# A change to a kernel

A Trainium2 kernel in raw Bass. Each change is traced through the code before it is run; then its result is given, and at the end why.

## The inputs

From the reference program:

~~~python
kernel_name = 'mk_vit_tower_d1_tok_img256_r4_82d0b5'
~~~

The reference program's inputs, by name, type and shape:

~~~text
x: float32 [128, 64, 75, 3]
L0_tok_A: float32 [75, 75]
L0_tok_W0: float32 [3, 128]
L0_tok_b0: float32 [128]
L0_tok_g0: float32 [128]
L0_tok_be0: float32 [128]
L0_tok_m0: float32 [128]
L0_tok_v0: float32 [128]
L0_tok_W1: float32 [128, 128]
L0_tok_b1: float32 [128]
L0_tok_g1: float32 [128]
L0_tok_be1: float32 [128]
L0_tok_m1: float32 [128]
L0_tok_v1: float32 [128]
L0_tok_W2: float32 [128, 64]
L0_tok_b2: float32 [64]
L0_tok_g2: float32 [64]
L0_tok_be2: float32 [64]
L0_tok_m2: float32 [64]
L0_tok_v2: float32 [64]
L0_attn_Wq: float32 [64, 64]
L0_attn_Wk: float32 [64, 64]
L0_attn_Wv: float32 [64, 64]
L0_attn_Wo: float32 [64, 64]
L0_ffn_Wg: float32 [64, 8]
L0_ffn_bg: float32 [8]
L0_ffn_W1: float32 [8, 64, 256]
L0_ffn_b1: float32 [8, 256]
L0_ffn_W2: float32 [8, 256, 64]
L0_ffn_b2: float32 [8, 64]
~~~

## The kernel

This version passes the check below. Parts that the changes do not touch are left out, as marked.

~~~python
from contextlib import ExitStack
import numpy as np
import concourse.bass as bass
from concourse import mybir
F32 = mybir.dt.float32
F16 = mybir.dt.float16
U32 = mybir.dt.uint32
ALU = mybir.AluOpType
ACT = mybir.ActivationFunctionType
X = mybir.AxisListType.X
P = 128
EPS = 1e-5
B, T, V, CIN = 128, 64, 75, 3
C = 128
D = 64
E, H = 8, 256
TOKENS = B * T
FRAMES = 5
BLOCK = 125
BLOCKS = FRAMES * V // BLOCK
GROUP = FRAMES * V
GROUPS = 8
HALF = GROUPS // 2 * FRAMES
STEP = 2 * HALF
ITERS = -(-TOKENS // STEP)
PADDED = ITERS * STEP
XCOLS = 2 * CIN * HALF
XLOADS = 10
YROWS = 4 * CIN + 2
# ... lines 30 to 37 left out
AWAY = [0, 3]
NEAR = [s for s in range(GROUPS) if s not in AWAY]
TAKEN = {4: 0, 7: 3}
PBUF = 4
HBUF = 4
TINY = 2.0 ** -60
SLACK = 1.001
TILE = 128
QUAD = 4
# ... lines 47 to 52 stand in the diff
ACT_HIGH = [e for e in range(CHUNKS) if e not in DVE_HIGH]
XTOP = 2.0 ** 10
def build(nc, dram, out):
    ctx = ExitStack()
    with ctx:
        def sb(name, shape, dt=F32):
            return ctx.enter_context(nc.sbuf_tensor(name, shape, dt))
        def sem(name):
            return ctx.enter_context(nc.semaphore(name))
        bank = [ctx.enter_context(nc.psum_tensor(f"bank{n}", [P, 512], F32)) for n in range(8)]
        xs = sb("xs", [P, PADDED * CIN])
        hbar = sb("hbar", [P, PADDED])
        ident = sb("ident", [P, P])
        ident16 = sb("ident16", [P, P], F16)
        causal = sb("causal", [P, P])
# ... lines 68 to 70 left out
        w0t = sb("w0t", [P, CIN])
# ... lines 72 to 81 left out
        wg = sb("wg", [D + 1, E])
# ... lines 83 to 110 left out
        w2s = sb("w2s", [P, D])
# ... lines 112 to 114 left out
        bias2 = sb("bias2", [P, D])
        mqk = sb("mqk", [D, D])
        nvo = sb("nvo", [D, D])
# ... lines 118 to 129 left out
        at = 0
        def again(cols, rows=P):
            nonlocal at
            view = xs[0:rows, at:at + cols]
            at += cols
# ... lines 135 to 158 stand in the diff
        egap = again(TILES)
        prob = again(2 * TILES)
        den = again(TILES)
        hit = again(TILES * E)
        wd = again(TILES * E)
        wds = again(TILES * E)
        w1hi = again(E * H // 2).bitcast(F16)
        w1lo = again(E * H // 2).bitcast(F16)
# ... lines 167 to 179 stand in the diff
        s_chain = sem("s_chain")
        s_stat = sem("s_stat")
        s_top = sem("s_top")
        s_asplit = sem("s_asplit")
# ... lines 184 to 210 left out
        away_h1 = sem("away_h1")
        away_q = sem("away_q")
        away_free = sem("away_free")
        hbar_done = sem("hbar_done")
# ... lines 215 to 220 stand in the diff
        b_xt = sem("b_xt")
        b_xtc = sem("b_xtc")
        b_s = sem("b_s")
        b_vo = sem("b_vo")
        b_sc = sem("b_sc")
        b_voc = sem("b_voc")
        b_lg = sem("b_lg")
# ... lines 228 to 233 stand in the diff
        b_x2h = sem("b_x2h")
        b_x2l = sem("b_x2l")
        b_gate = sem("b_gate")
        b_top = sem("b_top")
        s_onerow = sem("s_onerow")
        c_gap = sem("c_gap")
        c_exp = sem("c_exp")
        c_dve = sem("c_dve")
        c_wd = sem("c_wd")
        s_wstat = sem("s_wstat")
# ... lines 244 to 259 left out
        def alone(eng, semaphore, value):
            eng.wait_ge(semaphore, value)
            eng.sem_inc(s_alone, 1)
# ... lines 263 to 266 left out
        SMALL = [(ident, "ident"), (at32, "at"), (a32, "a"), (w0t, "w0t"), (bn0, "bn0"), (bn1, "bn1"), (w1, "w1")]
        LATE = [(causal, "causal"), (iota8, "iota8"), (w2, "w2"), (wq, "wq"), (wk, "wk"), (wv, "wv"), (wot, "wot"),
                (wg, "wg"), (eb1, "eb1"), (ew2, "ew2"), (eb2, "eb2")]
        @block.sync
        def _(sp):
# ... lines 272 to 275 left out
            per = PADDED * CIN // XLOADS
# ... lines 277 to 283 left out
            for b in range(BLOCKS):
                for row, rows, node, frame in SPANS[b]:
                    c0 = ABASE[b] + frame * V
                    for dst, src in ((ablkhi, ahi), (ablklo, alo)):
                        sp.dma_start(dst[row:row + rows, c0:c0 + V], src[node:node + rows, :]).then_inc(s_ablk, 16)
            def load_y(half):
                for k, part in enumerate((yhi, yhi, ylo, ylo)):
                    sp.dma_start(yt[CIN * k:CIN * k + CIN, half * HALF * V:(half + 1) * HALF * V],
                                 part[half * CIN * HALF:(half + 1) * CIN * HALF, :]).then_inc(yt_in[half], 16)
# ... lines 293 to 295 left out
            with sp.Fori(0, ITERS - 1) as i:
# ... lines 297 to 301 left out
            with sp.Fori(0, QUADS) as j:
                for h in range(2):
                    sp.wait_ge(o_done, 2 * j + h + 1)
                    src = ofin[:, h * 2 * D:(h + 1) * 2 * D].rearrange("p (t d) -> p t d", t=2)
                    sp.dma_start(out[bass.ds(j * QUAD + 2 * h, 2), :, :].rearrange("t p d -> p t d"), src)\
                      .then_inc(o_out[h], 16)
            sp.wait_ge(o_out[0], 16 + 16 * QUADS)
            sp.wait_ge(o_out[1], 16 + 16 * QUADS)
        @block.gpsimd
        def _(pool):
            pool.wait_ge(s_stat, 1)
            pool.partition_all_reduce(top[:, :], stat[:, :], P, bass.bass_isa.ReduceOp.max).then_inc(s_top, 1)
# ... lines 314 to 316 left out
            def p_low_part(G, s):
                pool.wait_ge(p_copied, 2 * G + 2)
                pool.tensor_tensor(ptlo[:, s % PBUF, :], pt[:, s % PBUF, :], pthi[:, s % PBUF, :], ALU.subtract)\
                    .then_inc(p_low, 1)
            p_low_part(0, 0)
            def body(i, first=False, last=False, more_x=True):
                for s in range(GROUPS):
                    if not (last and s + 1 >= GROUPS):
                        p_low_part(i * GROUPS + s + 1, s + 1)
                    if s - 2 in AWAY:
                        k = AWAY.index(s - 2)
                        pool.wait_ge(away_h1, i * len(AWAY) + k + 1)
                        if not first:
                            pool.wait_ge(away_free, (i - 1) * len(AWAY) + k + 1)
                        pool.tensor_tensor(qaway[:, k, :], h1away[:, :], abar[:, :, :].rearrange("p f u -> p (f u)"),
                                           ALU.mult).then_inc(away_q, 1)
                    if s == 2 and more_x:
                        pool.wait_ge(y_mm, i + 2)
                        pool.tensor_copy(xcur[:, :], xs[0:V, bass.ds(i * XCOLS + 2 * XCOLS, XCOLS)])\
                            .then_inc(xcur_in, 1)
            body(0, first=True)
            with pool.Fori(1, ITERS - 2) as i:
                body(i)
            body(ITERS - 2, more_x=False)
# ... lines 341 to 346 stand in the diff
                act.wait_ge(y_mm, i + 1)
                act.activation(yhi[:, :], bank[6][0:XCOLS, 0:V], ACT.Copy, scale=cols["sx"][0:XCOLS, :])\
                   .then_inc(y_hi_done, 1)
            def h0_high(G, s):
                act.wait_ge(l0_done, G + 1)
                act.activation(h0hi[:, s % HBUF, :], bank[s % 2][0:BLOCK, 0:BLOCKS * C], ACT.Relu).then_inc(hi_done, 1)
            def p_copy(G, s):
                act.wait_ge(a_done, G + 1)
                for dst in (pt, pthi):
                    act.activation(dst[:, s % PBUF, :], bank[2 + s % 2][:, 0:GROUP], ACT.Copy, scale=PSCALE)\
# ... lines 357 to 365 left out
            def body(i, first=False, last=False):
                for s in range(GROUPS):
                    G = i * GROUPS + s
                    if not (last and s + 3 >= GROUPS):
                        h0_high(G + 3, s + 3)
                    if not (last and s + 1 >= GROUPS):
                        if not (first and s + 1 < PBUF):
                            act.wait_ge(w1_done, G + 2 - PBUF)
                        p_copy(G + 1, s + 1)
                    if s - 1 in AWAY:
                        k = i * len(AWAY) + AWAY.index(s - 1)
                        act.wait_ge(w1_done, G)
                        if not (first and s - 1 == AWAY[0]):
                            act.wait_ge(away_q, k)
                        act.activation(h1away[:, :], bank[4 + (s - 1) % 2][:, 0:GROUP], ACT.Relu, bias=cols["beta1"])\
                           .then_inc(away_h1, 1)
                    if s == 0 and not last:
                        act.wait_ge(yt_in[0], 64 * (i + 1))
                        act.wait_ge(yt_in[1], 64 * (i + 1))
                        y_high(i + 1)
            body(0, first=True)
            with act.Fori(1, ITERS - 1) as i:
# ... lines 388 to 410 stand in the diff
                act.wait_ge(w_t, k + 1)
                if k >= 2:
                    act.wait_ge(b2_done, k - 1)
                act.activation(wdt[:, (k % 2) * TILE:(k % 2 + 1) * TILE], bank[k % 2][0:E * E, 0:TILE], ACT.Copy)\
                   .then_inc(w_tc, 1)
            act.activation(egap, den, ACT.Gelu)
            buf = lambda e: slice(e % SPARE * QTOK, (e % SPARE + 1) * QTOK)
            def gelu_of(n, e):
                act.wait_ge(z_done, n + 1)
                act.wait_ge(g_lo, n + 1)
                act.activation(gelu[:, buf(e)], bank[e % SPARE][:, :], ACT.Gelu, scale=cols["isz"],
                               bias=eb1[:, e:e + 1]).then_inc(z_act, 1)
            def gelu_high(n, e):
                act.wait_ge(z_act, SPARE + n + 1)
                act.wait_ge(y_prod, n + 1)
                act.activation(ghi[:, buf(e)], gelu[:, buf(e)], ACT.Copy, scale=cols["sg"]).then_inc(g_hi, 1)
            with act.Fori(0, QUADS) as j:
# ... lines 428 to 433 left out
        def _(v):
            links = [0]
            def link(ins):
                links[0] += 1
                ins.then_inc(s_chain, 1)
# ... lines 439 to 441 left out
            v.memset(ablkhi[:, :], 0.0).then_inc(s_asplit, 1)
            v.memset(ablklo[:, :], 0.0).then_inc(s_asplit, 1)
            v.sem_inc(y_used, 2)
# ... lines 445 to 453 stand in the diff
            link(v.memset(stat[:, :], 0.0))
            v.wait_ge(s_par, 16 * (len(SMALL) + 2))
            link(v.tensor_copy(ident16[:, :], ident[:, :]))
            link(v.tensor_reduce(stat[0:V, 1:2], a32[:, :], X, ALU.add, apply_absolute_value=True))
            for k, var in ((0, bn0[:, 4:5]), (1, bn1[:, 4:5])):
                link(v.tensor_scalar(vareps[:, k:k + 1], var, EPS, None, ALU.add))
            link(v.tensor_scalar(vareps[:, 2:2 + C], bn1row[:, 4, :], EPS, None, ALU.add))
            v.tensor_scalar(vareps[:, 2 + C:], bn2row[:, 4, :], EPS, None, ALU.add).then_inc(s_var, 1)
            v.wait_ge(s_root, 1)
            link(v.reciprocal(root[:, :], root[:, :]))
            link(v.scalar_tensor_tensor(newton[:, :], root[:, :], -0.5, root[:, :], ALU.mult, ALU.mult))
            link(v.tensor_tensor(newton[:, :], newton[:, :], vareps[:, :], ALU.mult))
            link(v.scalar_tensor_tensor(root[:, :], newton[:, :], 1.5, root[:, :], ALU.add, ALU.mult))
            def batchnorm(b, inverse, gain, beta):
                link(v.tensor_tensor(gain, inverse, b[1], ALU.mult))
                if beta is not None:
                    link(v.tensor_tensor(beta, b[0], b[3], ALU.subtract))
                    link(v.tensor_tensor(beta, beta, gain, ALU.mult))
                    link(v.tensor_tensor(beta, beta, b[2], ALU.add))
# ... lines 473 to 475 left out
            batchnorm([bn2row[:, k, :] for k in range(5)], root[:, 2 + C:], g2row[:, :], bias2[:, :])
            link(v.tensor_tensor(w1s[:, :], w1[:, :], g1row[:, :], ALU.mult))
            link(v.tensor_reduce(stat[:, 2:3], w1s[:, :], X, ALU.max, apply_absolute_value=True))
            link(v.tensor_scalar(w4[:, 0:CIN], w0t[:, :], c["g0"], None, ALU.mult))
            link(v.tensor_reduce(c["wsum"], w4[:, 0:CIN], X, ALU.add, apply_absolute_value=True))
            link(v.tensor_reduce(c["absb"], c["beta0"], X, ALU.add, apply_absolute_value=True))
            link(v.tensor_copy(stat[:, 3:4], c["wsum"]))
            link(v.tensor_copy(stat[:, 4:5], c["absb"]))
            per = PADDED * CIN // XLOADS
# ... lines 485 to 490 left out
            def power_of_two(dst, src):
                link(v.tensor_scalar(dst, src, TINY, None, ALU.max))
                link(v.tensor_single_scalar(dst.bitcast(U32), dst.bitcast(U32), 0x7F800000, ALU.bitwise_and))
            power_of_two(c["pra"], top[:, 1:2])
            link(v.reciprocal(c["ipra"], c["pra"]))
# ... lines 496 to 498 left out
            v.tensor_tensor(alo[:, :], ascaled[:, :], ahi[:, :], ALU.subtract).then_inc(s_asplit, 1)
# ... lines 500 to 541 left out
            v.sem_inc(s_set, 1)
            def y_low(i):
                v.wait_ge(y_hi_done, i + 1)
                v.scalar_tensor_tensor(ylo[:, :], bank[6][0:XCOLS, 0:V], c["sx"][0:XCOLS, :], yhi[:, :],
                                       ALU.mult, ALU.subtract).then_inc(y_split, 1)
            def h0_low(G, s):
                v.wait_ge(hi_done, G + 1)
                v.scalar_tensor_tensor(h0lo[:, s % HBUF, :], bank[s % 2][0:BLOCK, 0:BLOCKS * C], 0.0, h0hi[:, s % HBUF, :],
                                       ALU.max, ALU.subtract).then_inc(split_done, 1)
# ... lines 551 to 562 left out
            def sum_h1(i, s):
                frames = hbar[:, bass.ds(i * STEP + s * FRAMES, FRAMES)]
                if s in AWAY:
                    v.wait_ge(away_q, i * len(AWAY) + AWAY.index(s) + 1)
                    src, done = qaway[:, AWAY.index(s), :], away_free
                else:
                    v.wait_ge(q_done, i * len(NEAR) + NEAR.index(s) + 1)
                    src, done = q[:, NEAR.index(s) % 2, :], q_free
                v.tensor_reduce(frames, src.rearrange("p (f u) -> p f u", u=V), X, ALU.add).then_inc(done, 1)
            def body(i, first=False, last=False):
                for s in range(GROUPS):
                    back1 = (i - 1, GROUPS - 1) if s == 0 else (i, s - 1)
                    back2 = (i - 1, s + GROUPS - 2) if s < 2 else (i, s - 2)
                    if not (last and s + 3 >= GROUPS):
                        h0_low(i * GROUPS + s + 3, s + 3)
                    if back2[1] in NEAR and not (first and s < 2):
                        sum_h1(*back2)
                    if s == 0 and not last:
                        y_low(i + 1)
                    if s in TAKEN:
                        sum_h1(i, TAKEN[s])
                    if back1[1] in NEAR and not (first and s == 0):
                        weigh_h1(*back1)
            body(0, first=True)
            with v.Fori(1, ITERS - 1) as i:
                body(i)
            body(ITERS - 1, last=True)
# ... lines 590 to 593 left out
            link(v.tensor_tensor(w2s[:, :], w2[:, :], g2row[:, :], ALU.mult))
            link(v.tensor_reduce(c["absum"], abar[:, 0, :], X, ALU.add))
# ... lines 596 to 598 left out
            v.wait_ge(away_free, ITERS * len(AWAY))
            for s in AWAY:
                away = hbar[:, :].rearrange("p (i f) -> p i f", f=STEP)[:, :, s * FRAMES:(s + 1) * FRAMES]
                v.tensor_scalar(away, away, c["tmp"], None, ALU.subtract).then_inc(hbar_done, 1)
            v.wait_ge(s_mmset, 1)
            link(v.tensor_tensor(bias2[:, :], bias2[:, :], bank[7][:, 0:D], ALU.add))
            link(v.tensor_copy(mqk[:, :], bank[7][0:D, D:2 * D]))
            link(v.tensor_copy(nvo[:, :], bank[7][0:D, 2 * D:3 * D]))
            v.sem_inc(s_ready, 1)
            v.memset(xn2q[D:D + 1, :], 1.0).then_inc(s_onerow, 1)
            v.wait_ge(s_onerow, 1)
# ... lines 610 to 613 left out
            for w, hi, lo, k, p, scale in ((ew1, w1hi, w1lo, 0, "p1", "s1"), (ew2, w2hi, w2lo, 1, "p2", "s2")):
                power_of_two(c[p], wtop[:, k:k + 1])
                link(v.reciprocal(c[scale], c[p]))
                link(v.tensor_scalar(c[scale], c[scale], HTOP, None, ALU.mult))
                link(v.tensor_scalar(w[:, :], w[:, :], c[scale], None, ALU.mult))
                link(v.tensor_copy(hi, w[:, :]))
                link(v.tensor_tensor(lo, w[:, :], hi, ALU.subtract))
            link(v.tensor_scalar(c["isz"], c["p1"], 1.0 / (HTOP * XTOP), None, ALU.mult))
            link(v.scalar_tensor_tensor(c["gb"], wtop[:, 0:1], float(D) * 1.01, wtop[:, 2:3], ALU.mult, ALU.add))
            power_of_two(c["pg"], c["gb"])
            link(v.reciprocal(c["sg"], c["pg"]))
# ... lines 625 to 707 stand in the diff
                ins.then_inc(c_dve, 1)
                v.wait_ge(c_dve, n[0])
            pair = best.rearrange("p (t k) -> p t k", k=2)
            v.tensor_tensor(gap, pair[:, :, 1], pair[:, :, 0], ALU.subtract).then_inc(c_gap, 1)
            v.wait_ge(c_exp, 1)
            step(v.tensor_scalar(den, egap, 1.0, None, ALU.add))
            step(v.reciprocal(prob[:, 0:TILES], den))
# ... lines 715 to 717 left out
            expert = iota8[:, :].unsqueeze(1).broadcast_to([P, TILES, E])
            chosen = which.rearrange("p (t k) -> p t k", k=2)
            for k, dst in enumerate((wd3, hit3)):
                step(v.tensor_tensor(dst, expert, chosen[:, :, k:k + 1].broadcast_to([P, TILES, E]), ALU.is_equal))
                step(v.tensor_tensor(dst, dst, prob[:, k * TILES:(k + 1) * TILES].unsqueeze(2)
                                     .broadcast_to([P, TILES, E]), ALU.mult))
            step(v.tensor_tensor(wd, wd, hit, ALU.add))
            v.sem_inc(c_wd, 1)
            for k in range(TILES // E):
                v.wait_ge(b2_done, k + 1)
                part = h2all[:, k * E * D:(k + 1) * E * D]
                v.tensor_tensor(part, part, bank[2 + k % 2][:, :], ALU.add).then_inc(b2_used, 1)
            step(v.tensor_scalar(wds, wd, c["isy"], None, ALU.mult))
            v.wait_ge(b2_used, TILES // E)
            buf = lambda e: slice(e % SPARE * QTOK, (e % SPARE + 1) * QTOK)
            def gelu_low(j, e):
# ... lines 734 to 742 left out
                v.scalar_tensor_tensor(glo[:, buf(e)], gelu[:, buf(e)], c["sg"], ghi[:, buf(e)],
                                       ALU.mult, ALU.subtract).then_inc(g_lo, 1)
            WEIGHS = 12
            def weigh(j, half, pair, k):
                if pair == 0:
                    v.wait_ge(y_prod, SPARE + j * CHUNKS + (half + 1) * CHUNKS // 2)
                for t in range(2):
                    tile_no = 2 * pair + t
                    dst = ycomb[:, tile_no * E * D + half * E // 2 * D:tile_no * E * D + (half + 1) * E // 2 * D]
                    src = bank[4 + 2 * half + pair][:, t * E // 2 * D:(t + 1) * E // 2 * D]
                    w = wds[:, bass.ds((j * QUAD + tile_no) * E + half * E // 2, E // 2)]
                    v.tensor_tensor(dst.rearrange("p (e d) -> p e d", e=E // 2),
                                    src.rearrange("p (e d) -> p e d", e=E // 2),
                                    w.unsqueeze(2).broadcast_to([P, E // 2, D]), ALU.mult).then_inc(d_dve, 1)
                v.wait_ge(d_dve, j * WEIGHS + 2 * k + 2)
                if pair == 1:
                    v.sem_inc(y_used, 1)
            def add_up(j, pair):
                for t in range(2):
                    tile_no = 2 * pair + t
                    yc = ycomb[:, tile_no * E * D:(tile_no + 1) * E * D]
                    v.tensor_reduce(osum[:, tile_no * D:(tile_no + 1) * D], yc.rearrange("p (e d) -> p d e", e=E),
                                    X, ALU.add).then_inc(d_dve, 1)
                v.wait_ge(d_dve, j * WEIGHS + 8 + 2 * pair + 2)
                v.wait_ge(o_out[pair], 16 * j + 16)
                v.tensor_tensor(ofin[:, pair * 2 * D:(pair + 1) * 2 * D], osum[:, pair * 2 * D:(pair + 1) * 2 * D],
                                h2all[:, bass.ds((j * QUAD + 2 * pair) * D, 2 * D)], ALU.add).then_inc(o_done, 1)
            def body(j, behind):
                for e in range(CHUNKS):
                    gelu_low(j, e)
                    if behind and e in (2, 3):
                        weigh(j - 1, 1, e - 2, e)
                    if behind and e in (5, 7):
                        add_up(j - 1, (e - 5) // 2)
                    if e in (10, 11):
                        weigh(j, 0, e - 10, e - 10)
# ... lines 779 to 786 left out
        def _(pe):
# ... lines 788 to 790 left out
            def l0(s):
                g = s % GROUPS
                for b in range(BLOCKS):
                    n = (g * BLOCKS + b) * BLOCK
                    mm = pe.matmul(bank[s % 2][0:BLOCK, b * C:(b + 1) * C], yt[:, n:n + BLOCK], w0x[:, :],
                                   start=True, stop=True, skip_group_check=True)
                mm.then_inc(l0_done, 1)
            def a_product(s):
                first = True
                for b in range(BLOCKS):
                    width = len(SPANS[b]) * V
                    c0 = FIRST_FRAME[b] * V
                    for h, a in ((h0hi, ablkhi), (h0hi, ablklo), (h0lo, ablkhi)):
                        mm = pe.matmul(bank[2 + s % 2][:, c0:c0 + width], h[:, s % HBUF, b * C:(b + 1) * C],
                                       a[0:BLOCK, ABASE[b]:ABASE[b] + width], start=first,
                                       stop=(b == BLOCKS - 1 and h is h0lo), skip_group_check=True)
                        first = False
                mm.then_inc(a_done, 1)
            def w1_product(i, s):
                pe.wait_ge(p_low, i * GROUPS + s + 1)
                j, r = (i - 1, s - 2 + GROUPS) if s < 2 else (i, s - 2)
                if not (isinstance(j, int) and j < 0):
                    if r in AWAY:
                        pe.wait_ge(away_h1, j * len(AWAY) + AWAY.index(r) + 1)
                    else:
                        pe.wait_ge(q_done, j * len(NEAR) + NEAR.index(r) + 1)
                for w, p in ((w1shi, pthi), (w1slo, pthi), (w1shi, ptlo)):
                    mm = pe.matmul(bank[4 + s % 2][:, 0:GROUP], w[:, :], p[:, s % PBUF, :],
                                   start=(w is w1shi and p is pthi), stop=(p is ptlo))
                mm.then_inc(w1_done, 1)
# ... lines 821 to 835 left out
            def body(i, first=False, last=False):
                for s in range(GROUPS):
                    G = i * GROUPS + s
                    if not (last and s + 1 >= GROUPS):
                        pe.wait_ge(split_done, G + 2)
                    if s == 1:
                        pe.wait_ge(yt_in[1], 64 * (i + 1))
                    if s == 5 and not last:
                        pe.wait_ge(yt_in[0], 64 * (i + 2))
                    if not (last and s + 3 >= GROUPS):
                        l0(s + 3)
                    if not (last and s + 1 >= GROUPS):
                        if not (first and s == 0):
                            pe.wait_ge(p_copied, 2 * G)
                        a_product(s + 1)
                    if s == 0 and not last:
                        y_product(i + 1)
                    if not (first and s == 0):
                        w1_product(*((i - 1, GROUPS - 1) if s == 0 else (i, s - 1)))
            body(0, first=True)
            with pe.Fori(1, ITERS - 1) as i:
                body(i)
            body(ITERS - 1, last=True)
            w1_product(ITERS - 1, GROUPS - 1)
            pe.wait_ge(s_corr, 1)
            pe.matmul(bank[7][:, 0:D], corr[:, :], w2s[:, :], start=True, stop=True, skip_group_check=True)
            pe.matmul(bank[7][0:D, D:2 * D], wq[:, :], wk[:, :], start=True, stop=True, skip_group_check=True)
            pe.matmul(bank[7][0:D, 2 * D:3 * D], wv[:, :], wot[:, :], start=True, stop=True, skip_group_check=True)\
              .then_inc(s_mmset, 1)
# ... lines 865 to 902 stand in the diff
                    pe.wait_ge(w_tc, k - 1)
                pe.transpose(bank[k % 2][0:E * E, 0:TILE], wd[:, k * E * E:(k + 1) * E * E], ident[:, :])\
                  .then_inc(w_t, 1)
            transpose_weights(0)
            for k in range(TILES // E):
                if k + 1 < TILES // E:
                    transpose_weights(k + 1)
                pe.wait_ge(w_tc, k + 1)
                if k >= 2:
                    pe.wait_ge(b2_used, k - 1)
# ... lines 913 to 919 stand in the diff
                for w in (w1hi, w1lo):
                    mm = pe.matmul(bank[e % SPARE][:, :], w[:, e * P:(e + 1) * P], xn2t[:, bass.ds(j * QTOK, QTOK)],
                                   start=(w is w1hi), stop=(w is w1lo))
                mm.then_inc(z_done, 1)
            def y_product(j, e):
# ... lines 925 to 928 left out
                for t in range(QUAD):
                    at = (t % 2) * E // 2 * D + expert * D
                    b0 = e % SPARE * QTOK + t * TILE
                    for g, w in ((ghi, w2hi), (ghi, w2lo), (glo, w2hi)):
                        mm = pe.matmul(bank[4 + 2 * half + t // 2][:, at:at + D], g[:, b0:b0 + TILE],
# ... lines 934 to 936 left out
                mm.then_inc(y_prod, 1)
# ... lines 938 to 940 left out
            def body(j, last=False):
                for e in range(CHUNKS):
                    if e + AHEAD < CHUNKS:
                        z_product(j, e + AHEAD)
                    elif not last:
                        z_product(j + 1, e + AHEAD - CHUNKS)
                    y_product(j, e)
            with pe.Fori(0, QUADS - 1) as j:
                body(j)
            body(QUADS - 1, last=True)
def kernel(**inputs):
# ... lines 952 to 955 left out
    x = _np.zeros((PADDED, V, CIN), _np.float32)
    x[:TOKENS] = g["x"].reshape(TOKENS, V, CIN)
    bn = [_np.stack([g[f"L0_tok_{n}{i}"] for n in ("b", "g", "be", "m", "v")]) for i in range(3)]
# ... lines 959 to 961 left out
    token = _np.arange(TILE)
    allowed = (token[:, None] <= token[None, :]) & (token[:, None] // T == token[None, :] // T)
    arrays = {
        "x": x.reshape(2 * ITERS, HALF, V, CIN).transpose(2, 0, 3, 1).reshape(V, PADDED * CIN),
        "a": g["L0_tok_A"], "at": g["L0_tok_A"].T,
        "w0t": g["L0_tok_W0"].T, "w1": g["L0_tok_W1"], "w2": g["L0_tok_W2"],
        "bn0": bn[0].T, "bn1": bn[1].T, "bn1t": bn[1], "bn2t": bn[2],
# ... lines 969 to 985 left out
~~~

## The check

Each version is built for the chip and then run in the instruction-level simulator with its race detector on. The run must end, and the outputs must be finite and agree with the reference within bounds. A version can fail by a data race, a semaphore race, a deadlock, NaN or inf, wrong values, a read of memory that it has not written, or a refusal by the build. The simulator fills memory that was never written with NaN and refuses most reads of bytes that still belong to an earlier tile. The race detector takes semaphore waits and drains, with what follows from them, as order. Queue order serves between TensorE's matmuls and transposes, except in the row-tile case below; on another engine it does not order a compute instruction's write after an earlier compute instruction's read, whatever the distance. It also counts as data races, when nothing orders them, two engines on one PSUM bank and 32-partition quadrant, reads included; two matmuls from different row tiles of one tiling mode into one bank and quadrant; and two Pool instructions in which different Q7 cores both read or both write the same 16 partitions, the cores being counted from each operand's start partition. A wait on an engine's compute instruction covers its earlier compute instructions. Most reads of SBUF or PSUM bytes last written under another tensor's name are refused, padding included.

## Change 1, to the kernel above

~~~diff
--- before.py
+++ after.py
@@ -47,6 +47,8 @@
 QTOK = QUAD * TILE
 QUADS = TOKENS // QTOK
 TILES = TOKENS // TILE
+ROUNDS = QUADS // 2
+RTILES = 2 * QUAD
 CHUNKS = 2 * E
 SPARE = 4
 DVE_HIGH = [0, 7, 13]
@@ -135,24 +137,27 @@
             return view
         h2all = again(TILES * D)
         xn2t = again(TOKENS // 2).bitcast(F16)
-        hb = again(QTOK)
-        hs = again(QUAD * D)
-        bn = again(QUAD * 6)
-        mv = again(QUAD * 2)
-        ve = again(QUAD)
-        rstd = again(QUAD)
-        nt = again(QUAD)
-        xn = again(QUAD * D)
-        xnt = again(QTOK, D)
-        st = again(QTOK, D)
-        vo = again(QUAD * D)
-        attn = again(QTOK)
-        h2 = again(QUAD * D)
-        xn2 = again(QUAD * 2 * D)
-        xn2q = again(QTOK, D + 1)
-        gl = again(QUAD * E)
-        mx = again(QUAD * 8)
-        mi = again(QUAD * 8).bitcast(U32)
+        attention_at = at
+        hb = again(2 * QTOK)
+        hs = again(RTILES * D)
+        bn = again(RTILES * 6)
+        mv = [again(RTILES * 2), again(RTILES * 2)]
+        ve = again(RTILES)
+        rstd = again(RTILES)
+        nt = again(RTILES)
+        xn = again(RTILES * D)
+        xnt = again(2 * QTOK, D)
+        st = again(2 * QTOK, D)
+        vo = again(RTILES * D)
+        attn = again(2 * QTOK)
+        h2 = again(RTILES * D)
+        xc2 = again(RTILES * D)
+        xn2 = again(RTILES * 2 * D)
+        xn2q = again(2 * QTOK, D + 1)
+        gl = again(RTILES * E)
+        mx = again(RTILES * 8)
+        mi = again(RTILES * 8).bitcast(U32)
+        best_at = at
         best = again(TILES * 2)
         which = again(TILES * 2)
         gap = again(TILES)
@@ -167,13 +172,15 @@
         w2hi = again(CHUNKS * D // 2).bitcast(F16)
         w2lo = again(CHUNKS * D // 2).bitcast(F16)
         wdt = again(2 * TILE, E * E)
+        osum = again(QUAD * D)
+        ofin = again(QUAD * D)
+        assert at <= PADDED * CIN
+        at = attention_at
         gelu = again(SPARE * QTOK)
         ghi = again(SPARE * QTOK // 2).bitcast(F16)
         glo = again(SPARE * QTOK // 2).bitcast(F16)
         ycomb = again(QUAD * E * D)
-        osum = again(QUAD * D)
-        ofin = again(QUAD * D)
-        assert at <= PADDED * CIN
+        assert at <= best_at
         s_par = sem("s_par")
         s_late = sem("s_late")
         x_in = [sem(f"x_in{n}") for n in range(XLOADS)]
@@ -215,6 +222,7 @@
         hb_in = sem("hb_in")
         b_h = sem("b_h")
         b_dve = sem("b_dve")
+        b_own = sem("b_own")
         b_var = sem("b_var")
         b_root = sem("b_root")
         b_xn = sem("b_xn")
@@ -228,6 +236,7 @@
         b_at = sem("b_at")
         b_cx = sem("b_cx")
         b_h2 = sem("b_h2")
+        b_h2c = sem("b_h2c")
         b_xn2 = sem("b_xn2")
         b_x2t = sem("b_x2t")
         b_x2c = sem("b_x2c")
@@ -341,6 +350,22 @@
             body(ITERS - 1, last=True, more_x=False)
             pool.wait_ge(s_wstat, 1)
             pool.partition_all_reduce(wtop[:, :], wstat[:, :], P, bass.bass_isa.ReduceOp.max).then_inc(s_wtop, 1)
+            pool.wait_ge(hbar_done, len(AWAY))
+            def hb_copy(j):
+                for k in range(2):
+                    pool.wait_ge(b_h, 2 * j + k + 1)
+                    pool.tensor_copy(hb[:, k * QTOK:(k + 1) * QTOK], hbar[:, bass.ds((2 * j + k) * QTOK, QTOK)])\
+                        .then_inc(hb_in, 1)
+            def h2_copy(j):
+                for k in range(2):
+                    pool.wait_ge(b_h2, 2 * j + k + 1)
+                    pool.tensor_copy(h2all[:, bass.ds((2 * j + k) * QUAD * D, QUAD * D)],
+                                     h2[:, k * QUAD * D:(k + 1) * QUAD * D]).then_inc(b_h2c, 1)
+            hb_copy(0)
+            with pool.Fori(0, ROUNDS - 1) as j:
+                hb_copy(j + 1)
+                h2_copy(j)
+            h2_copy(ROUNDS - 1)
         @block.scalar
         def _(act):
             def y_high(i):
@@ -388,23 +413,27 @@
                 body(i)
             body(ITERS - 1, last=True)
             act.wait_ge(hbar_done, len(AWAY))
-            with act.Fori(0, QUADS) as j:
-                act.wait_ge(b_h, j + 1)
-                act.activation(hb, hbar[:, bass.ds(j * QTOK, QTOK)], ACT.Copy).then_inc(hb_in, 1)
+            act.wait_ge(s_onerow, 1)
+            part = lambda k: slice(k * QTOK, (k + 1) * QTOK)
+            with act.Fori(0, ROUNDS) as j:
                 act.wait_ge(b_var, 2 * j + 1)
                 act.activation(rstd, ve, ACT.Sqrt).then_inc(b_root, 1)
-                act.wait_ge(b_xt, j + 1)
-                act.activation(xnt, bank[1][0:D, :], ACT.Copy).then_inc(b_xtc, 1)
-                act.wait_ge(b_s, j + 1)
-                act.activation(st, bank[2][0:D, :], ACT.Copy).then_inc(b_sc, 1)
+                for k in range(2):
+                    act.wait_ge(b_xt, 2 * j + k + 1)
+                    act.activation(xnt[:, part(k)], bank[4 * k + 1][0:D, :], ACT.Copy).then_inc(b_xtc, 1)
+                for k in range(2):
+                    act.wait_ge(b_s, 2 * j + k + 1)
+                    act.activation(st[:, part(k)], bank[4 * k + 2][0:D, :], ACT.Copy).then_inc(b_sc, 1)
+                    act.wait_ge(b_vo, 2 * j + k + 1)
+                    act.activation(vo[:, k * QUAD * D:(k + 1) * QUAD * D], bank[4 * k + 3][:, 0:QUAD * D], ACT.Copy)\
+                       .then_inc(b_voc, 1)
                 act.wait_ge(b_var, 2 * j + 2)
                 act.activation(rstd, ve, ACT.Sqrt).then_inc(b_root, 1)
-                act.wait_ge(b_x2t, j + 1)
-                act.wait_ge(b_gate, j + 1)
-                act.wait_ge(s_onerow, 1)
-                act.activation(xn2q[0:D, :], bank[6][0:D, :], ACT.Copy).then_inc(b_x2c, 1)
-                act.activation(xn2t[:, bass.ds(j * QTOK, QTOK)], bank[6][:, :], ACT.Copy, scale=XTOP)\
-                   .then_inc(b_x2h, 1)
+                for k in range(2):
+                    act.wait_ge(b_x2t, 2 * j + k + 1)
+                    act.activation(xn2q[0:D, part(k)], bank[4 * k + 2][0:D, :], ACT.Copy).then_inc(b_x2c, 1)
+                    act.activation(xn2t[:, bass.ds((2 * j + k) * QTOK, QTOK)], bank[4 * k + 2][:, :], ACT.Copy,
+                                   scale=XTOP).then_inc(b_x2h, 1)
             act.wait_ge(c_gap, 1)
             act.activation(egap, gap, ACT.Exp).then_inc(c_exp, 1)
             for k in range(TILES // E):
@@ -445,9 +474,8 @@
             v.sem_inc(z_act, SPARE)
             v.sem_inc(g_lo, SPARE)
             v.sem_inc(y_prod, SPARE)
-            v.sem_inc(b_x2l, 1)
-            v.sem_inc(b_h, 1)
-            v.sem_inc(b_gate, 1)
+            v.sem_inc(b_h, 2)
+            v.sem_inc(b_h2c, 2)
             v.sem_inc(o_out[0], 16)
             v.sem_inc(o_out[1], 16)
             link(v.memset(yt[:, :], 1.0))
@@ -625,83 +653,110 @@
             link(v.tensor_scalar(c["sg"], c["sg"], HTOP, None, ALU.mult))
             link(v.tensor_scalar(c["isy"], c["pg"], 1.0 / HTOP, None, ALU.mult))
             link(v.scalar_tensor_tensor(c["isy"], c["isy"], 1.0 / HTOP, c["p2"], ALU.mult, ALU.mult))
-            def norm(j, which_norm, base, k, dst, src, copies=1):
-                for t in range(QUAD):
-                    v.bn_stats(bn[:, 6 * t:6 * t + 6], src[:, t * D:(t + 1) * D]).then_inc(b_dve, 1)
-                alone(v, b_dve, base + k + QUAD)
-                for t in range(QUAD):
-                    v.bn_aggr(mv[:, 2 * t:2 * t + 2], bn[:, 6 * t:6 * t + 6]).then_inc(b_dve, 1)
-                v.wait_ge(b_dve, base + k + 2 * QUAD)
-                v.tensor_scalar(ve, mv.rearrange("p (t s) -> p t s", s=2)[:, :, 1], EPS, None, ALU.add).then_inc(b_var, 1)
+            order = [0]
+            STEPS = 46
+            def own(ins):
+                order[0] += 1
+                ins.then_inc(b_dve, 1)
+            def settled(j, by_itself=False):
+                if by_itself:
+                    alone(v, b_dve, j * STEPS + order[0])
+                else:
+                    v.wait_ge(b_dve, j * STEPS + order[0])
+            tiles = lambda k: slice(k * QUAD, (k + 1) * QUAD)
+            chans = lambda k: slice(k * QUAD * D, (k + 1) * QUAD * D)
+            by_tile = lambda a: a.rearrange("p (t d) -> p t d", d=D)
+            def add_bias(j):
+                for k in range(2):
+                    v.wait_ge(b_h, 2 * j + k + 3)
+                    own(v.tensor_tensor(by_tile(hs[:, chans(k)]), by_tile(bank[4 * k][:, 0:QUAD * D]),
+                                        bias2[:, :].unsqueeze(1).broadcast_to([P, QUAD, D]), ALU.add))
+            def moments(at, which_norm, src):
+                settled(at)
+                for t in range(RTILES):
+                    own(v.bn_stats(bn[:, 6 * t:6 * t + 6], src[:, t * D:(t + 1) * D]))
+                settled(at, by_itself=True)
+                for t in range(RTILES):
+                    own(v.bn_aggr(mv[which_norm][:, 2 * t:2 * t + 2], bn[:, 6 * t:6 * t + 6]))
+            def center(at, j, which_norm, dst, src):
+                settled(at)
+                both = mv[which_norm].rearrange("p (t s) -> p t s", s=2)
+                v.tensor_scalar(ve, both[:, :, 1], EPS, None, ALU.add).then_inc(b_var, 1)
+                for k in range(2):
+                    mean = both[:, tiles(k), 0:1].broadcast_to([P, QUAD, D])
+                    own(v.tensor_tensor(by_tile(dst[:, chans(k)]), by_tile(src[:, chans(k)]), mean, ALU.subtract))
                 v.wait_ge(b_root, 2 * j + which_norm + 1)
-                v.reciprocal(rstd, rstd).then_inc(b_dve, 1)
-                k += 2 * QUAD + 1
-                v.wait_ge(b_dve, base + k)
-                v.scalar_tensor_tensor(nt, rstd, -0.5, rstd, ALU.mult, ALU.mult).then_inc(b_dve, 1)
-                k += 1
-                v.wait_ge(b_dve, base + k)
-                v.tensor_tensor(nt, nt, ve, ALU.mult).then_inc(b_dve, 1)
-                k += 1
-                v.wait_ge(b_dve, base + k)
-                v.scalar_tensor_tensor(rstd, nt, 1.5, rstd, ALU.add, ALU.mult).then_inc(b_dve, 1)
-                k += 1
-                v.wait_ge(b_dve, base + k)
-                for t in range(QUAD):
-                    to, by = dst[:, t * copies * D:(t + 1) * copies * D], src[:, t * D:(t + 1) * D]
-                    if copies > 1:
-                        to = to.rearrange("p (k d) -> p k d", k=copies)
-                        by = by.unsqueeze(1).broadcast_to([P, copies, D])
-                    last = v.tensor_scalar(to, by, mv[:, 2 * t:2 * t + 1], rstd[:, t:t + 1], ALU.subtract, ALU.mult)
-                    if t < QUAD - 1:
-                        last.then_inc(b_dve, 1)
-                return last, k + QUAD - 1
-            STEPS = 1 + 2 * (3 * QUAD + 3) + 1 + 1 + 2 * QUAD
-            with v.Fori(0, QUADS) as j:
-                base = j * STEPS
-                v.wait_ge(b_h, j + 2)
-                v.tensor_tensor(hs.rearrange("p (t d) -> p t d", t=QUAD),
-                                bank[0][:, 0:QUAD * D].rearrange("p (t d) -> p t d", t=QUAD),
-                                bias2[:, :].unsqueeze(1).broadcast_to([P, QUAD, D]), ALU.add).then_inc(b_dve, 1)
-                v.wait_ge(b_dve, base + 1)
-                last, k = norm(j, 0, base, 1, xn, hs)
-                last.then_inc(b_xn, 1)
-                v.wait_ge(b_vo, j + 1)
-                v.tensor_copy(vo, bank[3][:, 0:QUAD * D]).then_inc(b_voc, 1)
-                v.wait_ge(b_lg, j + 1)
-                v.scalar_tensor_tensor(attn.rearrange("p (t l) -> p t l", t=QUAD),
-                                       bank[4][:, :].rearrange("p (t l) -> p t l", t=QUAD), 0.0,
-                                       causal[:, :].unsqueeze(1).broadcast_to([P, QUAD, TILE]), ALU.max, ALU.mult)\
-                 .then_inc(b_at, 1)
-                v.wait_ge(b_cx, j + 1)
-                v.tensor_tensor(h2, hs, bank[5][:, 0:QUAD * D], ALU.add).then_inc(b_dve, 1)
-                k += 1
-                v.wait_ge(b_dve, base + k)
-                v.tensor_copy(h2all[:, bass.ds(j * QUAD * D, QUAD * D)], h2).then_inc(b_h2, 1)
-                last, k = norm(j, 1, base, k, xn2, h2, copies=2)
-                last.then_inc(b_xn2, 1)
-                v.wait_ge(b_x2h, j + 1)
-                low = xn2t[D:2 * D, bass.ds(j * QTOK, QTOK)]
-                v.scalar_tensor_tensor(low, bank[6][D:2 * D, :], XTOP, low, ALU.mult, ALU.subtract).then_inc(b_x2l, 1)
-                v.wait_ge(b_gate, j + 2)
-                v.tensor_copy(gl, bank[7][:, 0:QUAD * E]).then_inc(b_dve, 1)
-                k += 1
-                alone(v, b_dve, base + k)
-                for t in range(QUAD):
-                    v.max(mx[:, 8 * t:8 * t + 8], gl[:, E * t:E * t + E]).then_inc(b_dve, 1)
-                    k += 1
-                alone(v, b_dve, base + k)
-                for t in range(QUAD):
-                    v.max_index(mi[:, 8 * t:8 * t + 8], mx[:, 8 * t:8 * t + 8], gl[:, E * t:E * t + E]).then_inc(b_dve, 1)
-                    k += 1
-                v.wait_ge(b_dve, base + k)
+                own(v.reciprocal(rstd, rstd))
+                settled(at)
+                own(v.scalar_tensor_tensor(nt, rstd, -0.5, rstd, ALU.mult, ALU.mult))
+                settled(at)
+                own(v.tensor_tensor(nt, nt, ve, ALU.mult))
+                settled(at)
+                own(v.scalar_tensor_tensor(rstd, nt, 1.5, rstd, ALU.add, ALU.mult))
+                settled(at)
+            def choose(j):
+                gates = 2 * RTILES + 2
+                for k in range(2):
+                    v.wait_ge(b_gate, 2 * j + k + 1)
+                    v.tensor_copy(gl[:, k * QUAD * E:(k + 1) * QUAD * E], bank[4 * k + 3][:, 0:QUAD * E])\
+                     .then_inc(b_own, 1)
+                alone(v, b_own, j * gates + 2)
+                for t in range(RTILES):
+                    v.max(mx[:, 8 * t:8 * t + 8], gl[:, E * t:E * t + E]).then_inc(b_own, 1)
+                alone(v, b_own, j * gates + RTILES + 2)
+                for t in range(RTILES):
+                    v.max_index(mi[:, 8 * t:8 * t + 8], mx[:, 8 * t:8 * t + 8], gl[:, E * t:E * t + E]).then_inc(b_own, 1)
+                v.wait_ge(b_own, j * gates + gates)
                 first = lambda a: a.rearrange("p (t k) -> p t k", k=8)[:, :, 0:2]
-                v.tensor_copy(best[:, bass.ds(j * QUAD * 2, QUAD * 2)].rearrange("p (t k) -> p t k", k=2), first(mx))\
-                 .then_inc(b_top, 1)
-                v.tensor_copy(which[:, bass.ds(j * QUAD * 2, QUAD * 2)].rearrange("p (t k) -> p t k", k=2), first(mi))\
-                 .then_inc(b_top, 1)
+                for dst, src in ((best, mx), (which, mi)):
+                    v.tensor_copy(dst[:, bass.ds(j * RTILES * 2, RTILES * 2)].rearrange("p (t k) -> p t k", k=2),
+                                  first(src)).then_inc(b_top, 1)
                 v.wait_ge(b_top, 2 * j + 2)
-                v.wait_ge(b_h2, j + 1)
-                assert k == STEPS
+            def body(j, first=False, last=False):
+                order[0] = 2 + 2 * RTILES
+                center(j, j, 0, xn, hs)
+                for k in range(2):
+                    by = rstd[:, tiles(k)].unsqueeze(2).broadcast_to([P, QUAD, D])
+                    v.tensor_tensor(by_tile(xn[:, chans(k)]), by_tile(xn[:, chans(k)]), by, ALU.mult).then_inc(b_xn, 1)
+                if not first:
+                    choose(j - 1)
+                for k in range(2):
+                    v.wait_ge(b_lg, 2 * j + k + 1)
+                    v.scalar_tensor_tensor(attn[:, k * QTOK:(k + 1) * QTOK].rearrange("p (t l) -> p t l", t=QUAD),
+                                           bank[4 * k][:, :].rearrange("p (t l) -> p t l", t=QUAD), 0.0,
+                                           causal[:, :].unsqueeze(1).broadcast_to([P, QUAD, TILE]), ALU.max, ALU.mult)\
+                     .then_inc(b_at, 1)
+                for k in range(2):
+                    v.wait_ge(b_cx, 2 * j + k + 1)
+                    v.wait_ge(b_h2c, 2 * j + k + 1)
+                    v.tensor_tensor(h2[:, chans(k)], hs[:, chans(k)], bank[4 * k + 1][:, 0:QUAD * D], ALU.add)\
+                     .then_inc(b_h2, 1)
+                v.wait_ge(b_h2, 2 * j + 2)
+                moments(j, 1, h2)
+                center(j, j, 1, xc2, h2)
+                for k in range(2):
+                    by = rstd[:, tiles(k)].unsqueeze(2).unsqueeze(2).broadcast_to([P, QUAD, 2, D])
+                    v.tensor_tensor(xn2[:, k * 2 * QUAD * D:(k + 1) * 2 * QUAD * D]
+                                    .rearrange("p (t k d) -> p t k d", k=2, d=D),
+                                    by_tile(xc2[:, chans(k)]).unsqueeze(2).broadcast_to([P, QUAD, 2, D]), by, ALU.mult)\
+                     .then_inc(b_xn2, 1)
+                assert order[0] == STEPS, order[0]
+                order[0] = 0
+                if not last:
+                    add_bias(j + 1)
+                    moments(j + 1, 0, hs)
+                for k in range(2):
+                    v.wait_ge(b_x2h, 2 * j + k + 1)
+                    low = xn2t[D:2 * D, bass.ds((2 * j + k) * QTOK, QTOK)]
+                    v.scalar_tensor_tensor(low, bank[4 * k + 2][D:2 * D, :], XTOP, low, ALU.mult, ALU.subtract)\
+                     .then_inc(b_x2l, 1)
+            add_bias(0)
+            moments(0, 0, hs)
+            body(0, first=True)
+            with v.Fori(1, ROUNDS - 1) as j:
+                body(j)
+            body(ROUNDS - 1, last=True)
+            choose(ROUNDS - 1)
             n = [0]
             def step(ins):
                 n[0] += 1
@@ -865,38 +920,57 @@
             pe.wait_ge(s_ready, 1)
             tok = lambda t: slice(t * TILE, (t + 1) * TILE)
             ch = lambda t: slice(t * D, (t + 1) * D)
-            with pe.Fori(0, QUADS) as j:
-                pe.wait_ge(hb_in, j + 1)
-                for t in range(QUAD):
-                    mm = pe.matmul(bank[0][:, ch(t)], hb[:, tok(t)], w2s[:, :], start=True, stop=True)
-                mm.then_inc(b_h, 1)
-                alone(pe, b_xn, j + 1)
-                for t in range(QUAD):
-                    mm = pe.transpose(bank[1][0:D, tok(t)], xn[:, ch(t)], ident[:, :])
-                mm.then_inc(b_xt, 1)
-                alone(pe, b_xtc, j + 1)
-                pe.matmul(bank[2][0:D, :], mqk[:, :], xnt, start=True, stop=True).then_inc(b_s, 1)
-                for t in range(QUAD):
-                    mm = pe.matmul(bank[3][:, ch(t)], xnt[:, tok(t)], nvo[:, :], start=True, stop=True)
-                mm.then_inc(b_vo, 1)
-                pe.wait_ge(b_sc, j + 1)
-                for t in range(QUAD):
-                    mm = pe.matmul(bank[4][:, tok(t)], xnt[:, tok(t)], st[:, tok(t)], start=True, stop=True)
-                mm.then_inc(b_lg, 1)
-                pe.wait_ge(b_voc, j + 1)
-                pe.wait_ge(b_at, j + 1)
-                for t in range(QUAD):
-                    mm = pe.matmul(bank[5][:, ch(t)], attn[:, tok(t)], vo[:, ch(t)], start=True, stop=True)
-                mm.then_inc(b_cx, 1)
-                alone(pe, b_xn2, j + 1)
-                pe.wait_ge(b_x2l, j + 1)
-                for t in range(QUAD):
-                    mm = pe.transpose(bank[6][:, tok(t)], xn2[:, 2 * t * D:2 * (t + 1) * D], ident[:, :])
-                mm.then_inc(b_x2t, 1)
-                pe.wait_ge(b_x2c, j + 1)
-                for t in range(QUAD):
-                    mm = pe.matmul(bank[7][:, t * E:(t + 1) * E], xn2q[:, tok(t)], wg[:, :], start=True, stop=True)
-                mm.then_inc(b_gate, 1)
+            def h_product(j):
+                for k in range(2):
+                    pe.wait_ge(hb_in, 2 * j + k + 1)
+                    for t in range(QUAD):
+                        mm = pe.matmul(bank[4 * k][:, ch(t)], hb[:, tok(k * QUAD + t)], w2s[:, :], start=True, stop=True)
+                    mm.then_inc(b_h, 1)
+            def body(j, last=False):
+                for k in range(2):
+                    alone(pe, b_xn, 2 * j + k + 1)
+                    for t in range(QUAD):
+                        mm = pe.transpose(bank[4 * k + 1][0:D, tok(t)], xn[:, ch(k * QUAD + t)], ident[:, :])
+                    mm.then_inc(b_xt, 1)
+                for k in range(2):
+                    alone(pe, b_xtc, 2 * j + k + 1)
+                    pe.matmul(bank[4 * k + 2][0:D, :], mqk[:, :], xnt[:, k * QTOK:(k + 1) * QTOK], start=True, stop=True)\
+                      .then_inc(b_s, 1)
+                for k in range(2):
+                    for t in range(QUAD):
+                        mm = pe.matmul(bank[4 * k + 3][:, ch(t)], xnt[:, tok(k * QUAD + t)], nvo[:, :], start=True, stop=True)
+                    mm.then_inc(b_vo, 1)
+                for k in range(2):
+                    pe.wait_ge(b_sc, 2 * j + k + 1)
+                    for t in range(QUAD):
+                        mm = pe.matmul(bank[4 * k][:, tok(t)], xnt[:, tok(k * QUAD + t)], st[:, tok(k * QUAD + t)],
+                                       start=True, stop=True)
+                    mm.then_inc(b_lg, 1)
+                for k in range(2):
+                    pe.wait_ge(b_voc, 2 * j + k + 1)
+                    pe.wait_ge(b_at, 2 * j + k + 1)
+                    for t in range(QUAD):
+                        mm = pe.matmul(bank[4 * k + 1][:, ch(t)], attn[:, tok(k * QUAD + t)], vo[:, ch(k * QUAD + t)],
+                                       start=True, stop=True)
+                    mm.then_inc(b_cx, 1)
+                if not last:
+                    h_product(j + 1)
+                for k in range(2):
+                    alone(pe, b_xn2, 2 * j + k + 1)
+                    for t in range(QUAD):
+                        u = k * QUAD + t
+                        mm = pe.transpose(bank[4 * k + 2][:, tok(t)], xn2[:, 2 * u * D:2 * (u + 1) * D], ident[:, :])
+                    mm.then_inc(b_x2t, 1)
+                for k in range(2):
+                    pe.wait_ge(b_x2c, 2 * j + k + 1)
+                    for t in range(QUAD):
+                        mm = pe.matmul(bank[4 * k + 3][:, t * E:(t + 1) * E], xn2q[:, tok(k * QUAD + t)], wg[:, :],
+                                       start=True, stop=True)
+                    mm.then_inc(b_gate, 1)
+            h_product(0)
+            with pe.Fori(0, ROUNDS - 1) as j:
+                body(j)
+            body(ROUNDS - 1, last=True)
             pe.wait_ge(c_wd, 1)
             def transpose_weights(k):
                 if k >= 2:
@@ -913,7 +987,7 @@
                 pe.matmul(bank[2 + k % 2][:, :], wdt[:, (k % 2) * TILE:(k % 2 + 1) * TILE], eb2[:, :],
                           start=True, stop=True).then_inc(b2_done, 1)
             pe.wait_ge(b2_used, TILES // E)
-            pe.wait_ge(b_x2l, 1 + QUADS)
+            pe.wait_ge(b_x2l, QUADS)
             pe.wait_ge(b_top, 2 * QUADS)
             def z_product(j, e):
                 pe.wait_ge(z_act, j * CHUNKS + e + 1)
~~~

### Trace

1. The diff, hunk by hunk.
   - `ROUNDS` = 8 (8192 tokens, 64 tiles, 16 quads) and `RTILES` = 8.
   - Buffers: the attention scratch doubles, `mv` becomes a pair and `xc2` is new. `gelu`, `ghi`, `glo` and `ycomb` are moved back over the scratch, while `osum` and `ofin` go ahead.
   - Semaphores `b_own` and `b_h2c` are new.
   - Pool takes `hb_copy` and `h2_copy`.
   - ACT drops the `hb` copy, takes the `vo` copy and works on two quads with banks `4k..4k+3`.
   - DVE initial increments: `b_h` 2, `b_h2c` 2, none for `b_x2l` or `b_gate`.
   - DVE loop: rewritten around `moments`, `center` and a delayed `choose`.
   - PE loop: rewritten, with `h_product` one round ahead. The tail wait on `b_x2l` becomes `QUADS`.

2. Space. The scratch in words runs `hb` 0–1024, `hs` to 1536, `bn` to 1584, `mv` to 1616, `ve`, `rstd` and `nt` to 1640, `xn` to 2152, `xnt` to 3176, `st` to 4200, `vo` to 4712, `attn` to 5736, `h2` to 6248, `xc2` to 6760, `xn2` to 7784, and so on. The second view takes 2048 + 1024 + 1024 + 2048 = 6144 words, so `assert at <= best_at` holds. All are views of `xs`, so no tensor name changes. `ycomb` covers 4096–6144 and overlaps `h2`.

3. Do the `b_dve` counts agree? `add_bias` gives 2 and `moments` 8 + 8, which makes 18, the value of `order[0] = 2 + 2 * RTILES`. The first `center` gives 2 + 1 + 3 = 6, making 24. `moments` brings 40 and the second `center` 46, which equals `STEPS`. `add_bias(j + 1)` then starts from 0 with base (j+1)·46. The counts close.

4. Does `b_own` close? `gates` = 18. Two gate copies, eight `max` and eight `max_index` reach j·18 + 2, + 10 and + 18, which are the values awaited.

5. Can the prologue block?
   - `hb_copy(0)` waits for `b_h` 1 and 2, met by the initial 2. `h_product(0)` waits for `hb_in` 1 and 2, then raises `b_h` to 4. `add_bias(0)` waits for 3 and 4.
   - Pool trip 0 does `hb_copy(1)` on `b_h` 3 and 4, then `h2_copy(0)` on `b_h2` 1 and 2.
   - PE issues `h_product(1)` after the `b_cx` products, needing `hb_in` 4, which Pool can supply without `b_h2`.
   - DVE's `b_h2c` waits in round 0 are 1 and 2 (the initial value); in round 1 they are 3 and 4 (`h2_copy(0)`).
   - ACT's order is `b_var`, `b_xt`, `b_s`/`b_vo`, `b_var`, `b_x2t`. PE's order is xt, s, vo, lg, cx, xn2, gate, which serves it.
   - No cycle appears, in the middle or in round 7.

6. Banks `4k`: `h_product(j + 1)` overwrites the logits read for `attn`. PE has passed `pe.wait_ge(b_at, 2 * j + k + 1)` for both k. The logits in turn overwrite the data `add_bias` read, and `b_xn` comes later on DVE than those settled reads. This closes.

7. Banks `4k+1`: the context product follows `alone(pe, b_xtc, ...)`, so ACT has read the transpose. The next round's transposes follow `b_xn` of that round, which DVE raises after the `h2` additions it waited for with `b_h2`. This closes.

8. Banks `4k+2`: the `xn2` transposes follow `b_sc`. DVE's low part waits for `b_x2h`. The next round's `b_s` product follows that round's `b_xn`, issued after the low parts on DVE. The wait on an instruction covers earlier ones, so this closes.

9. Banks `4k+3`: the gate product writes `bank[4 * k + 3][:, t * E:(t + 1) * E]`, and DVE reads it in `choose` with `v.tensor_copy(gl[...], bank[4 * k + 3][:, 0:QUAD * E]).then_inc(b_own, 1)`. When is that read issued? `body(j)` calls `choose(j - 1)` only after both `b_xn` increments of round j. Does PE wait for it before reusing the bank?
   - Round 1: PE passes `alone(pe, b_xn, 3)` and 4, transposes, then `alone(pe, b_xtc, 3)` and 4, and issues `pe.matmul(bank[4 * k + 3][:, ch(t)], ...)` on columns 0–255 of bank 3, then bank 7.
   - `b_xtc` comes from ACT, which waited only for `b_xt`, a PE increment. `b_own` is awaited by DVE alone. `b_top` is awaited by PE only in the tail. The removed code held this with a second `b_gate` wait inside the DVE loop and the `b_voc` copy on DVE, and neither is left in this role.
   - The newest DVE increment that PE has seen is `b_xn` = 4, which precedes the `gl` copies.

   So the round 1 value product and the read of round 0's gate logits in columns 0–31 are unordered. ACT's `vo` copy of the same bank has no order with that read either. The Trainium skill's PSUM page says the hardware does not arbitrate between engines on one bank and quadrant, and that such an overlap raises a collision. This happens in every round from 1 to 7.

10. `h2all`: the removed DVE copy ended with `v.wait_ge(b_h2, j + 1)`. Pool now writes it with `b_h2c`. DVE's last waits are 2·7 + 1 = 15 and 16, met by the initial 2 plus the copies of rounds 0–6. `h2_copy(7)` raises 17 and 18, and no printed line waits for them; the new name cannot stand in unchanged lines. Its tiles 56–63 are then read and rewritten by `v.tensor_tensor(part, part, bank[2 + k % 2][:, :], ALU.add)` with k = 7. The later `ycomb` writes also overlap its `h2` source. This is a second unordered pair, between Pool and DVE.

11. Remaining places. `xn2q` rows 0–63 are rewritten by ACT in round j+1 after `b_x2t`, which PE raises after the previous gate product, so queue completion covers that read. The DVE operands have at most three free dimensions, and Pool touches SBUF only. `hb_copy` waits for `hbar_done`. Nothing there fails.

12. Weighing. The counts and wait order let the program run on to round 1, where the value product and the delayed gate copy meet on banks 3 and 7 with no semaphore between them. That holds on every schedule as far as ordering goes. The `h2all` tail race comes later. The forecast is a data race on PSUM banks `4k+3`.

Verdict before the run: it fails with a data race (chance of passing: 3 in 100).

### Result

The version failed with a data race.

~~~text
PsumBankConflict: PSUM bank conflict (core 0): PE WRITE(bank3) and the earlier DVE READ(bank3) both use PSUM bank 3, partitions 0-31, and nothing orders them: the earlier instruction is DVE instruction #4938 and engine PE is only synchronized with DVE instructions through #4937.
Prior Instruction I-1554 : DVE TensorCopy wait:S[b_gate]>=R[DVE_tmp_1551] out=[dt.float32@xs_set+17000:[[24600, 128], [1, 32]]] in=[dt.float32@bank3_set:[[512, 128], [1, 32]]]  update:S[b_own]++1
Current Instruction I-2835 :  PE Matmult out=[dt.float32@bank3_set:[[512, 128], [1, 64]]] in=[dt.float32@nvo_set:[[64, 64], [1, 64]], dt.float32@xs_set+10344:[[24600, 64], [1, 128]]] start_tensor_calc=True stop_tensor_calc=True tile_size=(64, 128) tile_position=(0, 0) 
~~~

## Trying a fix

Step 9 found it: PE I-2835 overwrites `bank3`, read by DVE #4938 (I-1554); PE knows DVE through #4937. A seeded release after the `gl` copies orders both banks. Step 10's `b_h2c` wait is added. PE's `b_top` wait wants 32, but eight rounds give 16; `2 * ROUNDS` mends that.

~~~diff
--- before.py
+++ after.py
@@ -224,4 +224,5 @@
         b_dve = sem("b_dve")
         b_own = sem("b_own")
+        b_glc = sem("b_glc")
         b_var = sem("b_var")
         b_root = sem("b_root")
@@ -477,4 +478,5 @@
             v.sem_inc(b_h, 2)
             v.sem_inc(b_h2c, 2)
+            v.sem_inc(b_glc, 1)
             v.sem_inc(o_out[0], 16)
             v.sem_inc(o_out[1], 16)
@@ -702,4 +704,5 @@
                      .then_inc(b_own, 1)
                 alone(v, b_own, j * gates + 2)
+                v.sem_inc(b_glc, 1)
                 for t in range(RTILES):
                     v.max(mx[:, 8 * t:8 * t + 8], gl[:, E * t:E * t + E]).then_inc(b_own, 1)
@@ -779,4 +782,5 @@
             step(v.tensor_tensor(wd, wd, hit, ALU.add))
             v.sem_inc(c_wd, 1)
+            v.wait_ge(b_h2c, 2 + QUADS)
             for k in range(TILES // E):
                 v.wait_ge(b2_done, k + 1)
@@ -937,4 +941,5 @@
                     pe.matmul(bank[4 * k + 2][0:D, :], mqk[:, :], xnt[:, k * QTOK:(k + 1) * QTOK], start=True, stop=True)\
                       .then_inc(b_s, 1)
+                pe.wait_ge(b_glc, j + 1)
                 for k in range(2):
                     for t in range(QUAD):
@@ -989,5 +994,5 @@
             pe.wait_ge(b2_used, TILES // E)
             pe.wait_ge(b_x2l, QUADS)
-            pe.wait_ge(b_top, 2 * QUADS)
+            pe.wait_ge(b_top, 2 * ROUNDS)
             def z_product(j, e):
                 pe.wait_ge(z_act, j * CHUNKS + e + 1)
~~~

The seed serves round 0, and round j then needs the release from `choose(j - 1)`, which depends only on gate products that PE has already issued, so no cycle arises. The tail totals are now 18 for `b_h2c` and 16 for `b_top`. One more semaphore is needed. Left-out lines that still count quads, or another order lost in the overlaid buffers, are the remaining risk; a pass is likely. Chance of passing: 82 in 100.

The patched version passed the check.

The patched version passed the simulator check; it was not run on a chip. The patch cures the fault. Its single release gives up one overlap: the first value product now also waits for the second `gl` copy. The forecast's "depends only on gate products that PE has already issued" leaves steps out: DVE reaches `choose(j - 1)` after the `b_xn` multiplies, which need ACT's `b_root`. PE has passed both `b_xn` waits of round j before it waits for `b_glc`, so its conclusion that no cycle arises stands. The `b_h2c` and `b_top` hunks were not tested alone.

## Why change 1 failed

A PSUM bank and quadrant used by two engines needs an order between them, reads included; the check states this rule and the Trainium skill's PSUM page supports it. Before the change, values used `bank[3]` and gates `bank[7]`, and DVE copied the gates before the next trip's `b_xn`, on which PE waited. On a chip nothing arbitrates such an overlap, and a late copy would read value products as gate logits.

The trace in hindsight. The forecast was right, and step 9 decided it.

One part of step 9 is false: "The removed code held this with a second `b_gate` wait inside the DVE loop". That wait orders DVE after PE. The `b_voc` copy, which the same sentence names, did not hold it either: PE awaited it only after the value product. The old protection was separate banks, with the gates read before the next trip's `b_xn`. Step 9 also says that ACT "waited only for `b_xt`". ACT waited for DVE's `b_var` earlier in the trip, but that increment precedes the copies, so the conclusion stands.

The trace missed a hang: the tail's `pe.wait_ge(b_top, 2 * QUADS)` could never be met, which the first try found from the code. No run reached it.

Step 10's `h2all` race is real by the code, though no run showed it. The patched version closes it with `v.wait_ge(b_h2c, 2 + QUADS)`, which awaits Pool's last copy.

To carry over. When a pipelining change makes two products share a PSUM bank and delays one reader, find the reader's increment that the next writer awaits. When the trip count halves, recount every final wait, unedited ones included.
